# Two-layer graph network with Gaussian relations and one routed expert per batch

A Trainium2 kernel in raw Bass, and a series of changes to it. Each change is traced through the code, then its result is given.

The kernel runs 64 row tiles (8 batches of 8) through one software-pipelined loop that each engine follows with its own lag. The adjacency and feature tiles are loaded and transposed by DMAs from the sync queue, cut into high and low F16 planes by Pool, and weighted by ACT and DVE. PE forms the first layer's products, then `z_product` units nine iterations behind and `o_product` units thirteen behind, the latter with the expert plane that the router chose, loaded into `w_sel`. Results and first-layer rows are spilled to `out_spill` and `x1_spill`, fetched back into SBUF areas whose first use is over, scaled, transposed, normalised and stored. All order between engines and DMAs comes from explicit semaphores.

## The inputs

The reference program's inputs, by name, type and shape:

~~~text
x: float32 [8, 1024, 512]
adj: float32 [8, 1024, 1024]
L0_gnn_mean_relation: float32 [4]
L0_gnn_precision_relation: float32 [4]
L0_gnn_W: float32 [4, 128, 512]
L1_gnn_router_w: float32 [512, 4]
L1_gnn_router_b: float32 [4]
L1_gnn_expert_w: float32 [4, 512, 512]
L1_gnn_bn_gamma: float32 [4, 512]
L1_gnn_bn_beta: float32 [4, 512]
~~~

## The kernel

This version passes the check below. Parts that the changes do not touch are left out, as marked.

~~~python
from contextlib import ExitStack
import concourse.bass as bass
from concourse import mybir
ALU = mybir.AluOpType
ACT = mybir.ActivationFunctionType
F32 = mybir.dt.float32
F16 = mybir.dt.float16
I32 = mybir.dt.int32
AX_X = mybir.AxisListType.X
P = 128
LN_EPS = 1e-5
BN_EPS = 1e-5
SUM_SCALE = 2.0 ** 60
X_SCALE = 2.0 ** 4
W0_SCALE = 2.0 ** 8
ADJ_SCALE = 2.0 ** 10
X1_SCALE = 2.0 ** 8
OUT_EPS = LN_EPS * X1_SCALE ** 2
Z_SCALE = 2.0
W_SCALE = 2.0 ** 8
SOLO = 2
OTHERS = (0, 1, 3)
COLUMN = {0: 0, 1: 1, 3: 2, 2: 3}
ADJ_RING = 3
X_RING = 10
RING = 6
Z_LAG = 9
O_LAG = 13
def wait(eng, sem, value):
    if value > 0:
        eng.wait_ge(sem, value)
def gnn_program(nc, x, adj, mean_rel, prec_rel, w0, router_w, router_b, expert_w, gamma, beta, x1_spill,
                out_spill, w_planes, out):
    NB, NR, D = x.shape
    NK = mean_rel.shape[0]
    E = expert_w.shape[0]
    T = NR // P
    C = D // P
    G = 4
    HALF = NR // 2
    TILES = NB * T
    KW = D // NK
    LAST = TILES + O_LAG + 2
    KEPT = TILES - O_LAG - 1
    assert KEPT == TILES - 2 * T + 2
    assert T == 8 and C == 4 and NK == 4 and HALF == 512 and KW == P and E == 4
    with ExitStack() as ctx:
        def sb(name, shape, dt=F32):
            return ctx.enter_context(nc.sbuf_tensor(name, shape, dt))
        def sem(name):
            return ctx.enter_context(nc.semaphore(name))
        def sems(name, n):
            return [sem(f"{name}{i}") for i in range(n)]
        adj_in = sb("adj_in", [P, ADJ_RING, NR])
        x_in = sb("x_in", [P, X_RING, D])
        adjT = sb("adjT", [P, 2, 2, T, NR], F16)
        x1p = sb("x1p", [P, 2, 2, T, D], F16)
        w_sel = sb("w_sel", [P, 2, C, D], F16)
        w0T = sb("w0T", [P, 2, C, D], F16)
        x_turn = sb("x_turn", [P, 2, 2, 2, C, P], F16)
        adj_cut = sb("adj_cut", [P, 2, 2, NR], F16)
        wgt = sb("wgt", [P, 2, NK - 1, NR])
        zT = sb("zT", [P, 2, 2, C, HALF], F16)
        o_stage = sb("o_stage", [P, 2, HALF])
        ident = sb("ident", [P, P])
        ones = sb("ones", [1, P])
        ones_h = sb("ones_h", [P, 2], F16)
        neg_mu = sb("neg_mu", [P, NK])
        two_var = sb("two_var", [P, NK])
# ... lines 70 to 103 left out
        ps_t = ctx.enter_context(nc.psum_tensor("ps_t", [P, 2, 512], F32))
        ps_z = ctx.enter_context(nc.psum_tensor("ps_z", [P, 2, 512], F32))
        ps_h = ctx.enter_context(nc.psum_tensor("ps_h", [P, 2, 512], F32))
        ps_o = ctx.enter_context(nc.psum_tensor("ps_o", [P, 512], F32))
        ps_s = ctx.enter_context(nc.psum_tensor("ps_s", [P, 512], F32))
# ... lines 109 to 115 left out
        gauss_landed, router_landed, bn_landed = sem("gauss_landed"), sem("router_landed"), sem("bn_landed")
        pe_h, pe_z, pe_o = (sem(f"pe_{k}") for k in ("h", "z", "o"))
        pe_mean, pe_score, pe_w0, pe_hot, pe_back = (sem(f"pe_{k}") for k in ("mean", "score", "w0", "hot", "back"))
        act_sq, act_w, act_solo = (sem(f"act_{k}") for k in ("sq", "w", "solo"))
# ... lines 120 to 134 left out
        pool_as, pool_ah, pool_al = (sem(f"pool_{k}") for k in ("as", "ah", "al"))
        pool_xs, pool_xh, pool_xl = (sem(f"pool_{k}") for k in ("xs", "xh", "xl"))
        pool_neg, pool_x1, pool_1h, pool_1l = (sem(f"pool_{k}") for k in ("neg", "x1", "1h", "1l"))
        o_back, x1_back, y_stored = (sems(name, RING) for name in ("o_back", "x1_back", "y_stored"))
        xT, x_cut = x_turn[:, 0], x_turn[:, 1]
        def flat(tensor, names):
            return tensor.rearrange(f"p {names} -> p ({names})")
        PART = T * D // 2
        wgt_flat = flat(wgt[:], "a k n")
        adjT_flat = flat(adjT[:], "a h t n").bitcast(F32)
        x1p_flat = flat(x1p[:], "a h t n").bitcast(F32)
        zT_flat = flat(zT[:], "a h c n").bitcast(F32)
        def part(whole, i, at=0):
            return whole[:, at + i * PART:at + (i + 1) * PART]
        def parts(whole, i):
            return [part(whole, i), part(whole, i + 1)]
        r_mv = adj_in[:, 2, 0:8 * T].rearrange("p (i t s) -> p i t s", i=4, s=2)
        r_neg, r_std, r_nmr, r_lnv = (adj_in[:, 2, k * 4 * T:(k + 1) * 4 * T].rearrange("p (i t) -> p i t", i=4) for k in (2, 3, 4, 5))
        FIRST_KEPT = (TILES - T) % X_RING
        assert FIRST_KEPT + G == X_RING
        o_areas = [parts(wgt_flat, 1),
                   [part(wgt_flat, 0), flat(adj_cut[:], "a h n").bitcast(F32)],
                   [flat(x_turn[:], "s a h c n").bitcast(F32), flat(w0T[:], "a c n").bitcast(F32)],
                   parts(adjT_flat, 2),
                   parts(adjT_flat, 4),
                   [part(x1p_flat, 3), flat(w_sel[:], "a c n").bitcast(F32)]]
        y_areas = [None,
                   parts(adjT_flat, 0),
                   parts(x1p_flat, 0),
                   [part(flat(adj_in[:], "a n"), 0), part(x1p_flat, 2)],
                   parts(adjT_flat, 6),
                   parts(zT_flat, 0)]
        o_buf = [[h.rearrange("p (a c n) -> p a c n", a=2, c=C // 2) for h in o] for o in o_areas]
# ... lines 168 to 170 left out
        def o_chunk(i, k):
            return o_buf[i][k // 2][:, :, k % 2, :]
        def o_part(i, k, half, columns=slice(0, HALF)):
            return o_buf[i][k // 2][:, half, k % 2, columns]
        def o_rows(n, k, t):
            half, at = t // G, t % G
            return o_part(n % RING, k, half, slice(at * P, (at + 1) * P) if n == 0 else slice(at, HALF, G))
        def rows_of(x, n):
            return x.rearrange("b (g t p) n -> b g p t n" if n == 0 else "b (g p t) n -> b g p t n", g=2, p=P)[batch_of(n)]
        o_lines = out_spill.rearrange("b w r -> b (w r)").rearrange("b (h p a c n) -> b h p a c n", h=2, p=P, a=2, c=C // 2)
        def y_row(i, t):
            return y_buf[i][t // G][:, t % G, :]
        early_in = flat(adjT[:, 1], "h t n").bitcast(F32).rearrange("p (e n) -> p e n", e=E)
        late_in = flat(w_sel[:], "a c n").bitcast(F32)
        plane_buf = [flat(x1p[:, 1], "h t n").rearrange("p (e a n) -> p e a n", e=2, a=2),
                     flat(zT[:], "a h c n").rearrange("p (e a n) -> p e a n", e=2, a=2)]
        def planes(e):
            return plane_buf[e // 2][:, e % 2]
        def expert_in(e):
            return early_in[:, e, :] if e < E - 1 else late_in
        def expert_half(i):
            return i // 2, slice(i % 2 * C * D // 2, (i % 2 + 1) * C * D // 2)
        w0_banks = [ps_z[:, 0, :], ps_z[:, 1, :], ps_o[:], ps_s[:]]
        w0_in = wgt_flat[:, 3 * NR:3 * NR + NK * D].rearrange("p (k d) -> p k d", k=NK)
        ps_y = [ps_t[:, 0, :], ps_t[:, 1, :], ps_h[:, 0, :], ps_h[:, 1, :]]
        def batch_of(n):
            return NB - 1 - n if n < 2 else n - 2
        def landed(sems_, n):
            return sems_[n % RING], n // RING * 32 + (32 if n % RING else 0)
        END_ROWS = NB * T - G
        def even_rows(j):
            return (j + 1) // 2 if j <= END_ROWS else END_ROWS // 2 + j - END_ROWS
        def is_even(j):
            return j % 2 == 0 or j >= END_ROWS
        BY_POOL = (2, 5)
        DVE_COLS, ACT_COLS = slice(0, 2 * P), slice(2 * P, HALF)
        def affine_done(n):
            if n in BY_POOL:
                return pool_affine, C * (BY_POOL.index(n) + 2)
            return act_affine, C * (n + 1 - sum(m < n for m in BY_POOL))
        def landed_o(n):
            return o_back[n % RING], 32 if n < RING else 64 + (32 if n % RING else 0)
        def std_group(n, half):
            return n + 1 + (half if n == 0 else 1) + (half if n == NB - 1 else 0)
        def second_bank(u):
            return u > KEPT + 2 and u % 2 == 1
        FLUSH = TILES - T + Z_LAG
        def z_unit(n):
            if n <= Z_LAG + 2:
                return ((), (0,), (1, 2))[n - Z_LAG] if n >= Z_LAG else ()
            return range(n - Z_LAG, min(TILES, n - Z_LAG + 1))
        def o_units(n):
            u = n - O_LAG
            if n == FLUSH:
                return range(u, TILES - T)
            if FLUSH < n < TILES - T + O_LAG:
                return range(0)
            return range(max(0, u), min(TILES, u + 1))
        def z_ahead_of_o(n):
            return z_taken_first(n) or (n - O_LAG) % T == 0
        def z_taken_first(n):
            return n in (FLUSH - 1, TILES - 1 + Z_LAG)
        def ps_out(u):
            return ps_t[:, 0, :] if second_bank(u) else ps_o[:]
        def out_unit(u):
            half, k = u % T // G, u % G
            if u >= KEPT:
                return o_part(0 if u // T == NB - 1 else 1, k, half)
            return o_stage[:, k % 2, :]
        BN_VAR, BN_DONE, BN_ALL = 16, 21, 23
        block = ctx.enter_context(nc.Block())
        @block.sync
        def _(sp):
            adj_tiles = adj.rearrange("b (t p) n -> (b t) p n", p=P)
            x_tiles = x.rearrange("b (t p) n -> (b t) p n", p=P)
            x1_pairs = x1_spill.rearrange("b (g t p) n -> (b g) p t n", t=2, p=P)
            def load_adj(m):
                wait(sp, act_solo, m - ADJ_RING + 1)
                sp.dma_start(adj_in[:, m % ADJ_RING, :], adj_tiles[m]).then_inc(adj_landed[m % ADJ_RING], 16)
            def load_x(m):
                if m >= X_RING:
                    pair = (m - X_RING) // 2
                    sp.wait_ge(x1_stored[pair % 5], 16 * (pair // 5 + 1))
                    sp.wait_ge(pool_1l, m - X_RING + 1)
                sp.dma_start(x_in[:, m % X_RING, :], x_tiles[m]).then_inc(x_landed[m % X_RING], 16)
            def turn_adj(m):
                b, t = m // T, m % T
                if m == T:
                    sp.wait_ge(dve_wlo, 2 * (E - 1))
                if t == 0:
                    wait(sp, pe_z, (b - 2) * T + G)
                if t == G:
                    wait(sp, pe_z, (b - 2) * T + T)
                sp.wait_ge(pool_al, m + 1)
                sp.dma_start_transpose(adjT[:, b % 2, :, :, t * P:(t + 1) * P].rearrange("p h t n -> p (h t) n"),
                                       flat(adj_cut[:, m % 2], "h n")).then_inc(adj_turned[m % 2], 16)
            def turn_x(m):
                wait(sp, pe_h, m - 1)
                sp.wait_ge(pool_xl, m + 1)
                sp.dma_start_transpose(xT[:, m % 2].rearrange("p h c n -> p (h c) n"),
                                       flat(x_cut[:, m % 2], "h c n")).then_inc(x_turned[m % 2], 16)
            def load_expert(e):
                sp.dma_start(expert_in(e).rearrange("p (c k) -> p c k", c=C),
                             expert_w.rearrange("e (c p) k -> e p c k", p=P)[e]).then_inc(experts_landed[e], 16)
            def fetch_o(n):
                i, b = n % RING, batch_of(n)
                if n == 1:
                    sp.wait_ge(dve_ws, NK * (TILES - 1))
                    for k in range(2):
                        sp.wait_ge(o_stored[k], KEPT // 2 * 16)
                        sp.dma_start(o_part(i, k, 0), o_lines[b, 0, :, 0, k, :]).then_inc(o_back[i], 16)
                elif 1 < n < NB:
                    if n == 2:
                        sp.wait_ge(pe_h, TILES)
                    elif n == 3:
                        sp.wait_ge(pe_z, TILES - T)
                    elif n == 4:
                        sp.wait_ge(pe_z, TILES)
                    elif n == 5:
                        sp.wait_ge(pe_o, TILES)
                    for k in range(2):
                        sp.wait_ge(o_stored[k], (b + 1) * T * 8)
                    if n >= RING:
                        for half in range(2):
                            sp.wait_ge(pe_back, (n - RING) * T + (half + 1) * G)
                            for h in range(2):
                                sp.dma_start(o_buf[i][h][:, half], o_lines[b, h, :, half]).then_inc(o_back[i], 16)
                        return
                    for h in range(2):
                        sp.dma_start(o_buf[i][h], o_lines[b, h]).then_inc(o_back[i], 16)
            def store_y(n):
                for g in range(2):
                    dst = rows_of(out, n)[g]
                    if n == NB - 1 and g == 1:
                        sp.wait_ge(dve_out, G // 2)
                        sp.dma_start(dst[:, 0:G // 2], y_buf[n][g][:, 0:G // 2]).then_inc(y_stored[n % RING], 16)
                        sp.wait_ge(act_out, G + G // 2)
                        sp.dma_start(dst[:, G // 2:G], y_buf[n][g][:, G // 2:G]).then_inc(y_stored[n % RING], 16)
                        continue
                    if n == NB - 2 and g == 1:
                        sp.wait_ge(act_out, G)
                    else:
                        sp.wait_ge(pool_out, n * T + (g + 1) * G - (G if n == NB - 1 else 0))
                    sp.dma_start(dst, y_buf[n][g]).then_inc(y_stored[n % RING], 16)
            def fetch_x1(n):
                i, b = n % RING, batch_of(n)
                if n >= RING:
                    sp.wait_ge(pe_back, (n - RING + 3) * T)
                elif n == 5:
                    sp.wait_ge(pe_o, TILES)
                elif n == 3:
                    sp.wait_ge(act_solo, TILES)
                elif n in (1, 2):
                    sp.wait_ge(pe_z, TILES - T)
                for pair in range(b * G, (b + 1) * G):
                    sp.wait_ge(x1_stored[pair % 5], 16 * (pair // 5 + 1))
                for g in range(2):
                    if n == 3 and g == 1:
                        sp.wait_ge(pe_z, TILES)
                    src = rows_of(x1_spill, n)[g]
                    sp.dma_start(y_buf[n][g], src).then_inc(x1_back[i], 16)
            sp.dma_start(two_var[:], prec_rel.rearrange("(o k) -> o k", o=1).broadcast_to([P, NK])).then_inc(gauss_landed, 16)
            load_adj(0)
            load_x(0)
            sp.dma_start(w0_in, w0.rearrange("n o d -> o n d")).then_inc(w0_landed, 16)
            load_adj(1)
            load_x(1)
            load_x(2)
            load_expert(0)
# ... lines 340 to 344 left out
            for n in range(LAST):
                b, u = n // T, n - O_LAG
                if n % 2 == 0 and 0 <= n - 4 < TILES - T:
                    pair = (n - 4) // 2
                    sp.wait_ge(pool_x1, 2 * pair + 2)
                    at = 2 * pair % X_RING
                    sp.dma_start(x1_pairs[pair], x_in[:, at:at + 2, :]).then_inc(x1_stored[pair % 5], 16)
                if n + 2 < TILES:
                    load_adj(n + 2)
                if n + 3 < TILES:
                    load_x(n + 3)
                if u % T == 0 and 0 <= u < TILES:
                    m = u // T
                    if m == NB - 1:
                        for i in range(1, 3):
                            fetch_o(i)
                            fetch_x1(i)
                        fetch_o(3)
                    sp.wait_ge(dve_route, m + 1)
                    wait(sp, pe_o, u)
                    if u == 0:
                        sp.wait_ge(planes_stored, 16 * E)
                    e = sp.value_load(sc_int[0:1, m % 2:m % 2 + 1], min_val=0, max_val=E - 1)
                    sp.dma_start(w_sel[:], w_planes[e]).then_inc(w_landed, 16)
                if n in (3, 5, 7, 9):
                    e = (n - 3) // 2
                    sp.wait_ge(dve_wlo, 2 * e + 2)
                    sp.dma_start(w_planes[e].rearrange("p a c k -> p a (c k)"), planes(e)).then_inc(planes_stored, 16)
                if n + 1 < TILES:
                    turn_adj(n + 1)
                if 0 <= u - 1 < KEPT:
                    half, k = (u - 1) % T // G, (u - 1) % G
                    sp.wait_ge(act_o, u)
                    dst = o_lines[(u - 1) // T, k // 2, :, half, k % 2, :]
                    sp.dma_start(dst, o_stage[:, k % 2, :]).then_inc(o_stored[k % 2], 16)
                if n + 2 < TILES:
                    turn_x(n + 2)
                if n in (0, 2, 4):
                    load_expert(n // 2 + 1)
                if n == 7:
                    with nc.allow_non_contiguous_dma("two small transposed tables"):
                        for k in range(C):
                            sp.dma_start(gamT[:, :, k], gamma[:, k * P:(k + 1) * P].rearrange("e p -> p e")).then_inc(bn_landed, 16)
                            sp.dma_start(betT[:, :, k], beta[:, k * P:(k + 1) * P].rearrange("e p -> p e")).then_inc(bn_landed, 16)
            fetch_x1(3)
            for n in range(4, RING):
                fetch_o(n)
                fetch_x1(n)
            fetch_o(6)
            store_y(0)
            fetch_o(7)
            store_y(1)
            fetch_x1(6)
            store_y(2)
            fetch_x1(7)
            for n in range(3, NB):
                store_y(n)
            for i in range(RING):
                sp.wait_ge(y_stored[i], len(range(i, NB, RING)) * 32 + (16 if i == (NB - 1) % RING else 0))
        @block.gpsimd
        def _(pool):
            g = nc.gpsimd
            def cut_adj(m):
                tile, cut = adj_in[:, m % ADJ_RING, :], adj_cut[:, m % 2]
                pool.wait_ge(adj_landed[m % ADJ_RING], 16 * (m // ADJ_RING + 1))
                if m == 0:
                    pool.wait_ge(dve_as, 1)
                else:
                    g.tensor_scalar(tile, tile, ADJ_SCALE, 1.0, ALU.mult, ALU.mult).then_inc(pool_as, 1)
                    pool.wait_ge(pool_as, m)
                wait(pool, adj_turned[m % 2], 16 * (m // 2))
                g.tensor_scalar(cut[:, 0, :], tile, 1.0, 1.0, ALU.mult, ALU.mult).then_inc(pool_ah, 1)
                pool.wait_ge(pool_ah, m + 1)
                g.tensor_tensor(cut[:, 1, :], tile, cut[:, 0, :], ALU.subtract).then_inc(pool_al, 1)
            def cut_x(m):
                tile, cut = x_in[:, m % X_RING, :], x_cut[:, m % 2].rearrange("p h c n -> p h (c n)")
                pool.wait_ge(x_landed[m % X_RING], 16 * (m // X_RING + 1))
                g.tensor_scalar(tile, tile, X_SCALE, 1.0, ALU.mult, ALU.mult).then_inc(pool_xs, 1)
                pool.wait_ge(pool_xs, m + 1)
                wait(pool, x_turned[m % 2], 16 * (m // 2))
                g.tensor_scalar(cut[:, 0, :], tile, 1.0, 1.0, ALU.mult, ALU.mult).then_inc(pool_xh, 1)
                pool.wait_ge(pool_xh, m + 1)
                g.tensor_tensor(cut[:, 1, :], tile, cut[:, 0, :], ALU.subtract).then_inc(pool_xl, 1)
            def norm_pair(p):
# ... lines 429 to 437 left out
                for m in (2 * p, 2 * p + 1):
# ... lines 439 to 443 left out
                    if t == 0:
                        wait(pool, pe_z, (b - 1) * T)
                        if b == 1:
                            pool.wait_ge(planes_stored, 16 * E)
# ... lines 448 to 478 left out
            def minus_mean(n, first, last):
                at, even, odd = n % 4, slice(first, last, 2), slice(first + 1, last, 2)
                pool.wait_ge(dve_mv2, even_rows(n * T + last))
                g.tensor_scalar(r_neg[:, at, even], r_mv[:, at, even, 0], -1.0, 1.0, ALU.mult, ALU.mult).then_inc(pool_small, 1)
                pool.wait_ge(dve_y2, n * T + last)
                g.tensor_scalar(r_neg[:, at, odd], r_mv[:, at, odd, 0], -1.0 / D, 1.0, ALU.mult, ALU.mult).then_inc(pool_small, 1)
                smalls[0] += 2
                pool.wait_ge(pool_small, smalls[0])
            def minus_mean_over_std(n, first, last):
                at, rows = n % 4, slice(first, last)
                g.tensor_tensor(r_nmr[:, at, rows], r_neg[:, at, rows], r_std[:, at, rows], ALU.mult).then_inc(pool_nmr, 1)
            def norm_rows(n, rows):
                for t in rows:
                    row = y_row(n, t)
                    g.tensor_scalar(row, row, r_neg[:, n % 4, t:t + 1], r_std[:, n % 4, t:t + 1],
                                    ALU.add, ALU.mult).then_inc(pool_out, 1)
            def affine(n):
                i, b = n % RING, batch_of(n)
                for k in range(C):
                    block = o_part(i, k, 1) if n == 0 else o_chunk(i, k)
                    g.tensor_scalar(block, block, b_sb[:, b, k:k + 1],
                                    b_sb[:, b, C + k:C + k + 1], ALU.mult, ALU.add).then_inc(pool_affine, 1)
# ... lines 501 to 525 left out
        def _(act):
# ... lines 527 to 530 left out
            def load_spread(k):
                act.reg_load(spread[k], spread_of[0:1, k:k + 1].bitcast(I32))
            def square(n, k, to):
                s.activation(to, adj_in[:, n % ADJ_RING, :], ACT.Square, bias=neg_mu[:, k:k + 1],
                             scale=spread[k]).then_inc(act_sq, 1)
            def weigh_others(n):
                act.wait_ge(act_sq, NK * n + NK - 1)
                w = flat(wgt[:, n % 2], "k n")
                s.activation(w, w, ACT.Exp, scale=-1.0).then_inc(act_w, 1)
            def weigh_solo(n):
                act.wait_ge(act_sq, NK * n + NK)
                wait(act, dve_ws, NK * n - 1)
                s.activation(tot, adj_in[:, n % ADJ_RING, :], ACT.Exp, scale=-1.0).then_inc(act_solo, 1)
            def sum_reciprocal(m):
                act.wait_ge(dve_tot, 3 * m + 3)
                s.activation(tot, tot, ACT.Ln, scale=SUM_SCALE).then_inc(act_ln, 1)
                act.wait_ge(act_ln, m + 1)
                s.activation(tot, tot, ACT.Exp, scale=-1.0).then_inc(act_rec, 1)
            def take_z(n):
                for u in z_unit(n):
                    half, k = u % T // G, u % G
                    act.wait_ge(pe_z, u + 1)
                    if k == 0:
                        wait(act, pe_o, u - G)
                    if u == 0:
                        act.wait_ge(planes_stored, 16 * E)
                    s.activation(zT[:, 0, half, k, :], ps_z[:, u % 2, :], ACT.Copy,
                                 scale=Z_SCALE / (ADJ_SCALE * X1_SCALE)).then_inc(act_z, 1)
            def take_o(n):
                for u in o_units(n):
                    k = u % G
                    act.wait_ge(pe_o, u + 1)
                    if u >= KEPT:
                        act.wait_ge(dve_ws, NK * (TILES if u // T == NB - 1 else TILES - 1))
                        for j in range(2):
                            act.wait_ge(adj_turned[j], 16 * TILES // 2)
                    else:
                        wait(act, o_stored[k % 2], u // 2 * 16)
                        wait(act, dve_ostat, u - 1)
                    if u == TILES - 1:
                        act.wait_ge(dve_ostat, TILES)
                    s.activation(out_unit(u), ps_out(u), ACT.Copy).then_inc(act_o, 1)
            for n in range(LAST):
                if n < TILES:
                    wait(act, pool_as, n)
                    wait(act, dve_ws, NK * (n - 1))
                    if n == 1:
                        act.wait_ge(pe_w0, C)
# ... lines 579 to 581 left out
                    for j, k in enumerate(OTHERS):
                        if n == 0:
                            load_spread(k)
                        square(n, k, wgt[:, n % 2, j, :])
                if 1 <= n <= 2 * E:
                    e, part_ = expert_half(n - 1)
                    act.wait_ge(experts_landed[e], 16)
                    s.activation(planes(e)[:, 0, part_], expert_in(e)[:, part_], ACT.Copy, scale=W_SCALE).then_inc(act_whi, 1)
                if z_taken_first(n - 1):
                    take_z(n - 1)
                take_o(n - 1)
                if not z_taken_first(n - 1):
                    take_z(n - 1)
                if 0 <= n - 1 < TILES:
                    sum_reciprocal(n - 1)
                if n < TILES:
                    weigh_others(n)
                    act.wait_ge(pool_al, n + 1)
                    if n == 0:
                        load_spread(SOLO)
                    square(n, SOLO, adj_in[:, n % ADJ_RING, :])
                    weigh_solo(n)
                if n == 0:
                    for c in range(C):
                        act.wait_ge(pe_w0, c + 1)
                        s.activation(w0T[:, 0, c, :], w0_banks[c], ACT.Copy, scale=W0_SCALE).then_inc(act_w0, 1)
            act.wait_ge(dve_bn, BN_VAR)
# ... lines 609 to 612 left out
            def affine(n, chunks):
                i, b = n % RING, batch_of(n)
                if n == 1:
                    act.wait_ge(dve_bn, BN_ALL)
                if n < 2:
                    act.wait_ge(act_o, TILES)
                if n > 0:
                    act.wait_ge(*landed_o(n))
                for k in chunks:
                    block = o_part(i, k, 0, ACT_COLS) if n == 0 else o_chunk(i, k)
                    s.activation(block, block, ACT.Identity,
                                 bias=b_sb[:, b, C + k:C + k + 1], scale=b_sb[:, b, k:k + 1]).then_inc(act_affine, 1)
            def odd_squares(n, h):
                for t in (h * G + 1, h * G + 3):
                    k = n * G + t // 2
                    act.wait_ge(dve_y2, n * T + t + 1)
                    wait(act, act_ssq, k - 1)
                    s.activation(ps_z[:, k % 2, :], y_row(n, t), ACT.Square, bias=r_mv[:, n % 4, t, 0:1],
                                 scale=-float(D), accum_out=r_mv[:, n % 4, t, 1:2]).then_inc(act_ssq, 1)
            def norm(n, rows):
                for t in rows:
                    row = y_row(n, t)
                    s.activation(row, row, ACT.Identity, bias=r_nmr[:, n % 4, t:t + 1],
                                 scale=r_std[:, n % 4, t:t + 1]).then_inc(act_out, 1)
            lns = [0]
            def inverse_std(n, first, last):
                at = n % 4
                groups = [(slice(first, last), 1.0)]
                if n * T + last <= END_ROWS:
                    groups = [(slice(first, last, 2), 1.0), (slice(first + 1, last, 2), float(D) ** -3)]
                    act.wait_ge(act_ssq, n * G + last // 2)
                act.wait_ge(dve_mv2, even_rows(n * T + last))
                for rows, scale in groups:
                    s.activation(r_lnv[:, at, rows], r_mv[:, at, rows, 1], ACT.Ln, bias=eps_out, scale=scale).then_inc(act_lnv, 1)
                lns[0] += len(groups)
                act.wait_ge(act_lnv, lns[0])
                s.activation(r_std[:, at, first:last], r_lnv[:, at, first:last], ACT.Exp, scale=-0.5).then_inc(act_std, 1)
# ... lines 650 to 670 left out
        def _(dve):
# ... lines 672 to 678 left out
            def split_w0():
                for c in range(C):
                    dve.wait_ge(act_w0, c + 1)
                    v.scalar_tensor_tensor(out=w0T[:, 1, c, :], in0=w0_banks[c], scalar=W0_SCALE, in1=w0T[:, 0, c, :],
                                           op0=ALU.mult, op1=ALU.subtract).then_inc(dve_w0, 1)
                dve.wait_ge(router_landed, 32)
                dve.wait_ge(pool_const, 3)
                v.tensor_scalar(iota_f[:], iota_i[:], 1.0 / E, None, ALU.mult).then_inc(dve_w0, 1)
                dve.wait_ge(dve_w0, C)
                v.tensor_scalar(sc_place, iota_i[:], 1.0 / E, None, ALU.mult).then_inc(dve_w0, 1)
            done = [0]
            def then(ins):
                done[0] += 1
                ins.then_inc(dve_bn, 1)
                dve.wait_ge(dve_bn, done[0])
            def expert_shares():
                dve.wait_ge(pe_hot, 1)
                then(v.tensor_copy(hot[:], ps_s[:, 64:64 + NB * E].rearrange("p (b e) -> p b e", b=NB)))
                then(v.tensor_reduce(e_cnt[:], hot[:].rearrange("p b e -> p e b"), AX_X, ALU.add))
                then(v.tensor_scalar(e_cnt[:], e_cnt[:], 1.0 / NR, None, ALU.max))
                then(v.reciprocal(e_cnt[:], e_cnt[:]))
                for b in range(NB):
                    last = v.tensor_tensor(hot_part[:, b, :], hot[:, b, :], e_cnt[:], ALU.mult)
                then(last)
                dve.wait_ge(bn_landed, 16 * 2 * C)
                v.tensor_scalar(betT[:], betT[:], X1_SCALE, None, ALU.mult)
                then(v.tensor_scalar(gamT[:], gamT[:], X1_SCALE, None, ALU.mult))
# ... lines 706 to 743 left out
            def low_z(u):
                dve.wait_ge(act_z, u + 1)
                half, k = u % T // G, u % G
                v.scalar_tensor_tensor(out=zT[:, 1, half, k, :], in0=ps_z[:, u % 2, :],
                                       scalar=Z_SCALE / (ADJ_SCALE * X1_SCALE), in1=zT[:, 0, half, k, :],
                                       op0=ALU.mult, op1=ALU.subtract).then_inc(dve_z, 1)
            def y_stats(m):
                dve.wait_ge(dve_y, m + 1)
                v.bn_stats(y_stat[:, m % 2, :], x_in[:, m % X_RING, :]).then_inc(dve_stat, 1)
            def y_mean_var(m):
                dve.wait_ge(dve_stat, m + 1)
                wait(dve, pool_x1, m // 2 * 2 - 2)
                v.memset(pad, 0.0)
                v.bn_aggr(y_mv[:, m // 2 % 2, m % 2, :], y_stat[:, m % 2, :]).then_inc(dve_mv, 1)
            def o_stats(u):
                b, half, k = u // T, u % T // G, u % G
                if u == TILES - 1:
                    dve.wait_ge(pe_o, u + 1)
                else:
                    dve.wait_ge(act_o, u + 1)
                v.bn_stats(o_stat[:, b % 2, k, half, :], ps_out(u) if u == TILES - 1 else out_unit(u)).then_inc(dve_ostat, 1)
                chunks = range(C) if k == 3 else ()
                if b == NB - 1:
# ... lines 767 to 804 left out
            def sum_of_two(n, j):
                if n not in range(TILES):
                    return
                if j == 0:
                    dve.wait_ge(act_w, n + 1)
                    dve.wait_ge(act_solo, n + 1)
                wait(dve, dve_tot, 3 * n + j if j else 0)
                v.tensor_tensor(tot, tot, wgt[:, n % 2, j, :], ALU.add).then_inc(dve_tot, 1)
            for n in range(LAST):
                if 0 <= n - 2 < TILES:
                    y_stats(n - 2)
                if n != FLUSH:
                    for u in z_unit(n - 1):
                        low_z(u)
                if 0 <= n - 2 < TILES:
                    y_mean_var(n - 2)
                for u in o_units(n - 1):
                    o_stats(u)
                if 1 <= n <= 2 * E:
                    e, part_ = expert_half(n - 1)
                    dve.wait_ge(act_whi, n)
                    v.scalar_tensor_tensor(out=planes(e)[:, 1, part_], in0=expert_in(e)[:, part_], scalar=W_SCALE,
                                           in1=planes(e)[:, 0, part_], op0=ALU.mult, op1=ALU.subtract).then_inc(dve_wlo, 1)
                if n % T == 3 and 0 < n // T <= NB:
                    b = n // T - 1
                    dve.wait_ge(pe_mean, b + 1)
# ... lines 831 to 833 left out
                if 0 <= n - 1 < TILES:
                    row_sums(n - 1)
                    if n == FLUSH - 1:
                        for u in z_unit(n):
                            low_z(u)
                else:
# ... lines 840 to 871 left out
            def batch_shares(first, last):
                count = last - first
                prod = bn_a[:, 0:count * 2 * C * E].rearrange("p (b k e) -> p b k e", k=2 * C, e=E)
                of_expert = e_sb[:].rearrange("p e k -> p k e").rearrange("p (o k) e -> p o k e", o=1)
                of_batch = hot[:, first:last, :].rearrange("p b (o e) -> p b o e", o=1)
                then(v.tensor_tensor(prod, of_expert.broadcast_to([P, count, 2 * C, E]),
                                     of_batch.broadcast_to([P, count, 2 * C, E]), ALU.mult))
                then(v.tensor_reduce(b_sb[:, first:last, :], prod, AX_X, ALU.add))
# ... lines 880 to 888 left out
            def tail_stats(j):
                d = even_rows(j)
                dve.wait_ge(dve_y2, j + 1)
                wait(dve, dve_mv2, d - 1)
                v.bn_stats(y_stat[:, d % 2, :], y_row(j // T, j % T)).then_inc(dve_stat2, 1)
            def tail_mean_var(j):
                d = even_rows(j)
                dve.wait_ge(dve_stat2, d + 1)
                if j == NB * T - 1:
                    dve.wait_ge(dve_mv2, d)
                v.memset(pad, 0.0)
                v.bn_aggr(r_mv[:, j // T % 4, j % T, :], y_stat[:, d % 2, :]).then_inc(dve_mv2, 1)
            dve.wait_ge(pool_1l, TILES)
            dve.wait_ge(dve_mv, TILES)
            for j in range(NB * T + 2):
                if j < NB * T:
                    n, t = j // T, j % T
                    if t == 0:
                        wait(dve, *landed(x1_back, n))
                    row = y_row(n, t)
                    if t == 0:
                        wait(dve, pool_out, (n - 3) * T)
                    dve.wait_ge(pe_back, j + 1)
                    if is_even(j):
# ... lines 913 to 929 left out
        def _(pe):
            te = nc.tensor
            PRODUCTS = ((0, 0), (0, 1), (1, 0))
# ... lines 933 to 938 left out
            pe.wait_ge(dve_w0, C + 2)
            def mean(b, half):
                for c in range(C):
                    for t in range(half * G, (half + 1) * G):
                        for side in range(2):
                            at = half * C + c
                            last = te.matmul(ps_s[:, at:at + 1], x1p[:, b % 2, side, t, c * P:(c + 1) * P], ones_h[:, 0:1],
                                             start=(t % G + side == 0), stop=(t % G == G - 1 and side == 1))
                return last
            def h_product(n):
                pe.wait_ge(x_turned[n % 2], 16 * (n // 2 + 1))
                wait(pe, dve_y, n - 1)
                for c in range(C):
                    for i, (left, right) in enumerate(PRODUCTS):
                        last = te.matmul(ps_h[:, n % 2, :], xT[:, n % 2, left, c, :], w0T[:, right, c, :],
                                         start=(c + i == 0), stop=(c == C - 1 and i == 2))
                last.then_inc(pe_h, 1)
            def z_product(u):
                b, half, k = u // T, u % T // G, u % G
                if k == 0:
                    for j in range(2):
                        pe.wait_ge(adj_turned[j], 16 * (u + G) // 2)
                wait(pe, dve_z, u - 1)
                for t in range(T):
                    if u % T == 0:
                        pe.wait_ge(pool_1l, u + t + 1)
                    for i, (left, right) in enumerate(PRODUCTS):
                        last = te.matmul(ps_z[:, u % 2, :], x1p[:, b % 2, left, t, k * P:(k + 1) * P],
                                         adjT[:, b % 2, right, t, half * HALF:(half + 1) * HALF],
                                         start=(t + i == 0), stop=(t == T - 1 and i == 2))
                last.then_inc(pe_z, 1)
                if u % T == 0:
                    mean(b, 1).then_inc(pe_mean, 1)
            def o_product(u):
                half, k = u % T // G, u % G
                if u % T == 0:
                    pe.wait_ge(w_landed, 16 * (u // T + 1))
                if k == 0:
                    pe.wait_ge(dve_z, u + G)
                if second_bank(u):
                    pe.wait_ge(dve_ws, NK * TILES)
                wait(pe, act_o, u - 1 if u > KEPT + 2 else u)
                for c in range(C):
                    for i, (left, right) in enumerate(PRODUCTS):
                        last = te.matmul(ps_out(u), w_sel[:, left, c, k * P:(k + 1) * P], zT[:, right, half, c, :],
                                         start=(c + i == 0), stop=(c == C - 1 and i == 2))
                last.then_inc(pe_o, 1)
            for n in range(LAST):
                if n % T == 4 and 0 < n // T <= NB:
                    b = n // T - 1
                    pe.wait_ge(dve_sumT, 2 * b + 2)
# ... lines 990 to 1007 left out
                if n % T == 6 and 0 <= n - 6 < TILES:
                    b = n // T
                    pe.wait_ge(pool_1l, b * T + G)
                    wait(pe, dve_route, b)
                    mean(b, 0)
            for n in range(NB):
                for t in range(T):
# ... lines 1015 to 1020 left out
                    if n > 0 and t == 0:
                        pe.wait_ge(*affine_done(n))
                    wait(pe, dve_y2, n * T + t - 3)
                    for c in range(C):
                        last = te.transpose(ps_y[t % 4][:, c * P:(c + 1) * P], o_rows(n, c, t),
                                            ident[:])
                    last.then_inc(pe_back, 1)
_INS = ['x', 'adj', 'L0_gnn_mean_relation', 'L0_gnn_precision_relation', 'L0_gnn_W', 'L1_gnn_router_w',
        'L1_gnn_router_b', 'L1_gnn_expert_w', 'L1_gnn_bn_gamma', 'L1_gnn_bn_beta']
def kernel(**inputs):
# ... lines 1031 to 1036 left out
    for name in _INS:
        a = _np.ascontiguousarray(inputs[name])
        arrays[f"in_{name}_dram"] = a
        args.append(nc.dram_tensor(f"in_{name}_dram", a.shape, _mybir.dt.from_np(a.dtype), kind="ExternalInput").ap())
    nb, rows, width = inputs['x'].shape
    x1_spill = nc.dram_tensor("x1_spill", (nb, rows, width), F32, kind="Internal").ap()
    out_spill = nc.dram_tensor("out_spill", (nb, width, rows), F32, kind="Internal").ap()
    out = nc.dram_tensor("out_0_dram", (nb, rows, width), F32, kind="ExternalOutput").ap()
    experts, _, wide = inputs['L1_gnn_expert_w'].shape
    w_planes = nc.dram_tensor("w_planes", (experts, 128, 2, width // 128, wide), _mybir.dt.float16, kind="Internal").ap()
# ... lines 1047 to 1050 left out
~~~

## The check

Each version is built for the chip and then run in the instruction-level simulator with its race detector on. The run must end, and the outputs must be finite and agree with the reference within bounds. A version can fail by a data race (a PSUM bank conflict among them), a semaphore race, a deadlock, NaN or inf, wrong values, a read of memory that it has not written, or a refusal by the build. The simulator fills memory that was never written with NaN and refuses most reads of bytes that still belong to an earlier tile.

## Change 1, to the kernel above

~~~diff
--- before.py
+++ after.py
@@ -361,8 +361,8 @@
                             fetch_x1(i)
                         fetch_o(3)
                     sp.wait_ge(dve_route, m + 1)
-                    wait(sp, pe_o, u)
-                    if u == 0:
+                    wait(sp, pe_o, u + 1)
+                    if m == 0:
                         sp.wait_ge(planes_stored, 16 * E)
                     e = sp.value_load(sc_int[0:1, m % 2:m % 2 + 1], min_val=0, max_val=E - 1)
                     sp.dma_start(w_sel[:], w_planes[e]).then_inc(w_landed, 16)
@@ -387,9 +387,9 @@
                             sp.dma_start(gamT[:, :, k], gamma[:, k * P:(k + 1) * P].rearrange("e p -> p e")).then_inc(bn_landed, 16)
                             sp.dma_start(betT[:, :, k], beta[:, k * P:(k + 1) * P].rearrange("e p -> p e")).then_inc(bn_landed, 16)
             fetch_x1(3)
-            for n in range(4, RING):
-                fetch_o(n)
-                fetch_x1(n)
+            fetch_x1(4)
+            fetch_o(5)
+            fetch_x1(5)
             fetch_o(6)
             store_y(0)
             fetch_o(7)
~~~

The change makes each `w_sel` load in the sync loop wait for `pe_o` at `u + 1` instead of `u`, and writes the loop over `n` = 4 and 5 out as single fetch calls. Two things are to be checked: whether `pe_o` can reach `u + 1` before that `w_sel` load is issued, and whether every `o_buf` area and its `o_back` count are still filled by a `fetch_o` call.

`u` is `n - O_LAG`, so SP reaches the load for batch 0 at `n` = 13 with `u` = 0. There `wait(sp, pe_o, u + 1)` is a real wait for `pe_o` at 1. That count comes from `last.then_inc(pe_o, 1)`, at the end of `o_product(0)`. Since `u % T == 0`, `o_product(0)` opens with `pe.wait_ge(w_landed, 16 * (u // T + 1))`, a wait for 16. The 16 is added by `sp.dma_start(w_sel[:], w_planes[e]).then_inc(w_landed, 16)`, which stands below the `pe_o` wait in the same SP iteration. SP holds the load until unit 0 is done, PE holds unit 0 until the load has landed, and both counts stay at 0.

The written-out calls are `fetch_x1(4)`, `fetch_o(5)` and `fetch_x1(5)`; areas 1 to 3 are filled in the `m == NB - 1` block, and `fetch_o(6)` and `fetch_o(7)` follow. `fetch_o(4)` has lost its call, while ACT's `affine` for `n` = 4 waits for `o_back[4]` at 32. This second fault lies behind the main loop, which SP never leaves, so the circle at `n` = 13 is met first.

Verdict: it deadlocks.

Result: the version deadlocked.

~~~text
DeadlockException: Deadlock detected!
simulate(): machine quiescent with 13 timeline(s) still parked — deadlock:
  Core 0: PE waits for SP, SP waits for PE.
  Core 0: PE is stuck at I-7488 (EventSemaphore, just before kernel.py:983): w_landed (Sem124) is 0 and must be >= 16. SP I-234 (DMACopy, kernel.py:368) would add 16, but comes 5 instructions after I-220, where SP is stuck; 7 more instructions would add to it.
  Core 0: SP is stuck at I-220 (EventSemaphore, just before kernel.py:367): pe_o (Sem136) is 0 and must be >= 1. PE I-7500 (Matmult, kernel.py:983) would add 1, but comes 12 instructions after I-7488, where PE is stuck; 63 more instructions would add to it.
  Core 0: ACT is stuck at I-30
~~~

## Change 2, to the kernel above

~~~diff
--- before.py
+++ after.py
@@ -361,8 +361,8 @@
                             fetch_x1(i)
                         fetch_o(3)
                     sp.wait_ge(dve_route, m + 1)
-                    wait(sp, pe_o, u)
-                    if u == 0:
+                    wait(sp, pe_o, u + 1)
+                    if m == 0:
                         sp.wait_ge(planes_stored, 16 * E)
                     e = sp.value_load(sc_int[0:1, m % 2:m % 2 + 1], min_val=0, max_val=E - 1)
                     sp.dma_start(w_sel[:], w_planes[e]).then_inc(w_landed, 16)
@@ -375,7 +375,7 @@
                 if 0 <= u - 1 < KEPT:
                     half, k = (u - 1) % T // G, (u - 1) % G
                     sp.wait_ge(act_o, u)
-                    dst = o_lines[(u - 1) // T, k // 2, :, half, k % 2, :]
+                    dst = out_spill.rearrange("b (c p) n -> b c p n", p=P)[(u - 1) // T, k, :, half * HALF:(half + 1) * HALF]
                     sp.dma_start(dst, o_stage[:, k % 2, :]).then_inc(o_stored[k % 2], 16)
                 if n + 2 < TILES:
                     turn_x(n + 2)
~~~

The change raises the `pe_o` wait before each `w_sel` load from `u` to `u + 1`, and stores `o_stage` into `out_spill` through a chunk-by-row view instead of `o_lines`. Two things are to be checked: whether `pe_o` can reach `u + 1` before that load is issued, and whether the addresses written in `out_spill` are those from which `fetch_o` reads the same unit.

The load for batch 0 belongs to SP's iteration `n` = 13, where `u` = 0. With the new line SP waits there for `pe_o` at 1. PE adds that 1 on the last matmul of `o_product(0)`, and `o_product(0)` begins with `pe.wait_ge(w_landed, 16 * (u // T + 1))`, that is 16. The DMA into `w_sel` that adds 16 to `w_landed` is issued only after SP's wait. So SP waits for unit 0, unit 0 waits for the load, and the load waits for SP: `pe_o` and `w_landed` both remain 0.

The new store view puts chunk `k`, partition p, at element 131072k + 1024p + 512·`half` of a batch. `fetch_o` still reads through `o_lines`, where the same unit lies at 262144·(`k // 2`) + 2048p + 1024·`half` + 512·(`k % 2`). Element 512 is written as chunk 0, half 1, and read as chunk 1, half 0, so the spilled units come back mixed. This second fault needs a first store at `u` = 1, iteration 14, and SP stops in iteration 13.

Verdict: it deadlocks.

Result: the version deadlocked.

~~~text
DeadlockException: Deadlock detected!
simulate(): machine quiescent with 13 timeline(s) still parked — deadlock:
  Core 0: PE waits for SP, SP waits for PE.
  Core 0: PE is stuck at I-7493 (EventSemaphore, just before kernel.py:983): w_landed (Sem124) is 0 and must be >= 16. SP I-234 (DMACopy, kernel.py:368) would add 16, but comes 5 instructions after I-220, where SP is stuck; 7 more instructions would add to it.
  Core 0: SP is stuck at I-220 (EventSemaphore, just before kernel.py:367): pe_o (Sem136) is 0 and must be >= 1. PE I-7505 (Matmult, kernel.py:983) would add 1, but comes 12 instructions after I-7493, where PE is stuck; 63 more instructions would add to it.
  Core 0: ACT is stuck at I-30
~~~

## Change 3, to the kernel above

~~~diff
--- before.py
+++ after.py
@@ -327,7 +327,7 @@
                 for g in range(2):
                     if n == 3 and g == 1:
                         sp.wait_ge(pe_z, TILES)
-                    src = rows_of(x1_spill, n)[g]
+                    src = x1_spill.rearrange("b (g t p) n -> b g p t n", g=2, p=P)[b, g]
                     sp.dma_start(y_buf[n][g], src).then_inc(x1_back[i], 16)
             sp.dma_start(two_var[:], prec_rel.rearrange("(o k) -> o k", o=1).broadcast_to([P, NK])).then_inc(gauss_landed, 16)
             load_adj(0)
@@ -353,16 +353,16 @@
                     load_adj(n + 2)
                 if n + 3 < TILES:
                     load_x(n + 3)
-                if u % T == 0 and 0 <= u < TILES:
-                    m = u // T
+                if (u + 1) % T == 0 and 0 <= u + 1 < TILES:
+                    m = (u + 1) // T
                     if m == NB - 1:
                         for i in range(1, 3):
                             fetch_o(i)
                             fetch_x1(i)
                         fetch_o(3)
                     sp.wait_ge(dve_route, m + 1)
-                    wait(sp, pe_o, u)
-                    if u == 0:
+                    wait(sp, pe_o, u + 1)
+                    if m == 0:
                         sp.wait_ge(planes_stored, 16 * E)
                     e = sp.value_load(sc_int[0:1, m % 2:m % 2 + 1], min_val=0, max_val=E - 1)
                     sp.dma_start(w_sel[:], w_planes[e]).then_inc(w_landed, 16)
~~~

The change makes `fetch_x1` read `x1_spill` with one row order for all batches, and issues each `w_sel` load one iteration earlier behind `pe_o` at `u + 1`. Two things are to be checked: whether the rows in `y_buf` match those that `o_rows` and `store_y` use for each batch, and whether `dve_route` and `pe_o` can reach their counts at the earlier place.

`x1_pairs` writes `x1_spill` in natural row order, and `fetch_x1` runs only for `n` from 1 up. For those batches `o_rows` takes `slice(at, HALF, G)`, so the transpose for slot t puts node 512g + 4p + t on partition p. `store_y` writes partition p, slot t through `rows_of(out, n)`, whose `(g p t)` order is again row 512g + 4p + t. The new source view is `(g t p)`, which loads row 512g + 128t + p into that place of `y_buf`. The two agree only where 3p = 127t, at t = 0, p = 0 and t = 3, p = 127: two rows of 512. Output row 4, for example, is built on the first-layer row 1. No count changes, so nothing stops the run.

The load for batch m moves to iteration 8m + 12 and waits for `pe_o` at 8m, the units up to 8m - 1 that read the old `w_sel`. Held back meanwhile are `turn_adj(8m + 13)`, `turn_x(8m + 14)` and the store of unit 8m - 2, none of which those units read. The rows of seven batches are mismatched, and the output is wrong.

Verdict: it gives wrong values.

Result: the version gave wrong values.

~~~text
output 0 (8, 1024, 512): relative error 1.136e+00 (under 2e-2 is asked for); farthest at (2, 764, 288): -4.787008285522461 for 4.573363780975342
~~~

## Change 4, to the kernel above

~~~diff
--- before.py
+++ after.py
@@ -53,7 +53,7 @@
             return [sem(f"{name}{i}") for i in range(n)]
         adj_in = sb("adj_in", [P, ADJ_RING, NR])
         x_in = sb("x_in", [P, X_RING, D])
-        adjT = sb("adjT", [P, 2, 2, T, NR], F16)
+        adjT = sb("adjT", [P, 2, 2, 2, T, HALF], F16)
         x1p = sb("x1p", [P, 2, 2, T, D], F16)
         w_sel = sb("w_sel", [P, 2, C, D], F16)
         w0T = sb("w0T", [P, 2, C, D], F16)
@@ -141,7 +141,7 @@
             return tensor.rearrange(f"p {names} -> p ({names})")
         PART = T * D // 2
         wgt_flat = flat(wgt[:], "a k n")
-        adjT_flat = flat(adjT[:], "a h t n").bitcast(F32)
+        adjT_flat = flat(adjT[:], "a g h t n").bitcast(F32)
         x1p_flat = flat(x1p[:], "a h t n").bitcast(F32)
         zT_flat = flat(zT[:], "a h c n").bitcast(F32)
         def part(whole, i, at=0):
@@ -180,7 +180,7 @@
         o_lines = out_spill.rearrange("b w r -> b (w r)").rearrange("b (h p a c n) -> b h p a c n", h=2, p=P, a=2, c=C // 2)
         def y_row(i, t):
             return y_buf[i][t // G][:, t % G, :]
-        early_in = flat(adjT[:, 1], "h t n").bitcast(F32).rearrange("p (e n) -> p e n", e=E)
+        early_in = flat(adjT[:, 1], "g h t n").bitcast(F32).rearrange("p (e n) -> p e n", e=E)
         late_in = flat(w_sel[:], "a c n").bitcast(F32)
         plane_buf = [flat(x1p[:, 1], "h t n").rearrange("p (e a n) -> p e a n", e=2, a=2),
                      flat(zT[:], "a h c n").rearrange("p (e a n) -> p e a n", e=2, a=2)]
@@ -219,6 +219,8 @@
             if n <= Z_LAG + 2:
                 return ((), (0,), (1, 2))[n - Z_LAG] if n >= Z_LAG else ()
             return range(n - Z_LAG, min(TILES, n - Z_LAG + 1))
+        def z_halves(n):
+            return z_unit(n)[:1], z_unit(n)[1:]
         def o_units(n):
             u = n - O_LAG
             if n == FLUSH:
@@ -262,7 +264,7 @@
                 if t == G:
                     wait(sp, pe_z, (b - 2) * T + T)
                 sp.wait_ge(pool_al, m + 1)
-                sp.dma_start_transpose(adjT[:, b % 2, :, :, t * P:(t + 1) * P].rearrange("p h t n -> p (h t) n"),
+                sp.dma_start_transpose(adjT[:, b % 2, t // G, :, :, t % G * P:(t % G + 1) * P].rearrange("p h t n -> p (h t) n"),
                                        flat(adj_cut[:, m % 2], "h n")).then_inc(adj_turned[m % 2], 16)
             def turn_x(m):
                 wait(sp, pe_h, m - 1)
@@ -285,7 +287,7 @@
                     elif n == 3:
                         sp.wait_ge(pe_z, TILES - T)
                     elif n == 4:
-                        sp.wait_ge(pe_z, TILES)
+                        sp.wait_ge(pe_z, TILES - G)
                     elif n == 5:
                         sp.wait_ge(pe_o, TILES)
                     for k in range(2):
@@ -326,6 +328,7 @@
                     sp.wait_ge(x1_stored[pair % 5], 16 * (pair // 5 + 1))
                 for g in range(2):
                     if n == 3 and g == 1:
+                        fetch_o(4)
                         sp.wait_ge(pe_z, TILES)
                     src = rows_of(x1_spill, n)[g]
                     sp.dma_start(y_buf[n][g], src).then_inc(x1_back[i], 16)
@@ -353,16 +356,16 @@
                     load_adj(n + 2)
                 if n + 3 < TILES:
                     load_x(n + 3)
-                if u % T == 0 and 0 <= u < TILES:
-                    m = u // T
+                if (u + 1) % T == 0 and 0 <= u + 1 < TILES:
+                    m = (u + 1) // T
                     if m == NB - 1:
                         for i in range(1, 3):
                             fetch_o(i)
                             fetch_x1(i)
                         fetch_o(3)
                     sp.wait_ge(dve_route, m + 1)
-                    wait(sp, pe_o, u)
-                    if u == 0:
+                    wait(sp, pe_o, u + 1)
+                    if m == 0:
                         sp.wait_ge(planes_stored, 16 * E)
                     e = sp.value_load(sc_int[0:1, m % 2:m % 2 + 1], min_val=0, max_val=E - 1)
                     sp.dma_start(w_sel[:], w_planes[e]).then_inc(w_landed, 16)
@@ -546,8 +549,8 @@
                 s.activation(tot, tot, ACT.Ln, scale=SUM_SCALE).then_inc(act_ln, 1)
                 act.wait_ge(act_ln, m + 1)
                 s.activation(tot, tot, ACT.Exp, scale=-1.0).then_inc(act_rec, 1)
-            def take_z(n):
-                for u in z_unit(n):
+            def take_z(units):
+                for u in units:
                     half, k = u % T // G, u % G
                     act.wait_ge(pe_z, u + 1)
                     if k == 0:
@@ -588,14 +591,15 @@
                     act.wait_ge(experts_landed[e], 16)
                     s.activation(planes(e)[:, 0, part_], expert_in(e)[:, part_], ACT.Copy, scale=W_SCALE).then_inc(act_whi, 1)
                 if z_taken_first(n - 1):
-                    take_z(n - 1)
+                    take_z(z_halves(n - 1)[0])
                 take_o(n - 1)
                 if not z_taken_first(n - 1):
-                    take_z(n - 1)
+                    take_z(z_halves(n - 1)[0])
                 if 0 <= n - 1 < TILES:
                     sum_reciprocal(n - 1)
                 if n < TILES:
                     weigh_others(n)
+                    take_z(z_halves(n - 1)[1])
                     act.wait_ge(pool_al, n + 1)
                     if n == 0:
                         load_spread(SOLO)
@@ -814,7 +818,7 @@
                 if 0 <= n - 2 < TILES:
                     y_stats(n - 2)
                 if n != FLUSH:
-                    for u in z_unit(n - 1):
+                    for u in (*z_halves(n - 2)[1], *z_halves(n - 1)[0]):
                         low_z(u)
                 if 0 <= n - 2 < TILES:
                     y_mean_var(n - 2)
@@ -964,7 +968,7 @@
                         pe.wait_ge(pool_1l, u + t + 1)
                     for i, (left, right) in enumerate(PRODUCTS):
                         last = te.matmul(ps_z[:, u % 2, :], x1p[:, b % 2, left, t, k * P:(k + 1) * P],
-                                         adjT[:, b % 2, right, t, half * HALF:(half + 1) * HALF],
+                                         adjT[:, b % 2, half, right, t, :],
                                          start=(t + i == 0), stop=(t == T - 1 and i == 2))
                 last.then_inc(pe_z, 1)
                 if u % T == 0:
~~~

The change regroups `adjT` by output half, splits z units through `z_halves`, loads `w_sel` one iteration earlier, and calls `fetch_o(4)` inside `fetch_x1(3)` behind a lower `pe_z` count. Two things are to be checked: whether `z_product` has finished with `adjT` parts 4 and 5 at `TILES - G`, and whether `o_buf[4]` is fetched exactly once, before `affine` works on it.

In the new shape one half of one batch slot of `adjT` is 2·8·512 F16, or 4096 F32, which is two parts of `PART` = 2048. Parts 4 and 5 are therefore `adjT[:, 1, 0]`, half 0 of the odd batches. Batch 7 reads it last, in units 56 to 59, and `pe_z` at `TILES - G` = 60 counts all four, so the lower count is enough.

`fetch_x1(3)` now calls `fetch_o(4)` at `g == 1`. The loop `for n in range(4, RING):` is still there and calls `fetch_o(4)` again. Each call waits for `pe_z` 60 and `o_stored` 192, then issues two DMAs from `o_lines[2, h]` into parts 4 and 5. Neither waits for `o_back[4]`. Both use SP's queue, and the Trainium skill, "DMA: Bandwidth & Descriptors", states that a later DMA on the same queue may finish its write before an earlier one. The second write of part 4 is thus unordered against the first: a data race on `adjT`. A chip is exposed too, since `affine` starts in place at `o_back[4]` = 32 and the second copy can overwrite scaled values.

Verdict: it fails with a data race.

Result: the version failed with a data race.

~~~text
RaceCondition: Single-core race (core 0)
WRITE(adjT) without proper synchronization with prior op WRITE(adjT) that updates o_back4 to 16, but this WRITE only waited on o_back4 >= 0. Both are SDMA packets (numbered per (queue, engine) ring, over the whole run, in the order their producers registered them): prior is packets on HWDGE queue of SP (qSPDynamicHW) engines 0,1,2,3,4,5,6,7,8,9,10,11,12,13,14,15 (#373 on engine 0); current is packets on HWDGE queue of SP (qSPDynamicHW) engines 0,1,2,3,4,5,6,7,8,9,10,11,12,13,14,15 (#376 on engine 0): same ring (engine 0), but no packet from #373 up to (not including) #376 carries DMB or WB, an [cut]
[cut]
~~~

## Change 5, to the kernel above

~~~diff
--- before.py
+++ after.py
@@ -53,7 +53,7 @@
             return [sem(f"{name}{i}") for i in range(n)]
         adj_in = sb("adj_in", [P, ADJ_RING, NR])
         x_in = sb("x_in", [P, X_RING, D])
-        adjT = sb("adjT", [P, 2, 2, T, NR], F16)
+        adjT = sb("adjT", [P, 2, 2, 2, T, HALF], F16)
         x1p = sb("x1p", [P, 2, 2, T, D], F16)
         w_sel = sb("w_sel", [P, 2, C, D], F16)
         w0T = sb("w0T", [P, 2, C, D], F16)
@@ -141,7 +141,7 @@
             return tensor.rearrange(f"p {names} -> p ({names})")
         PART = T * D // 2
         wgt_flat = flat(wgt[:], "a k n")
-        adjT_flat = flat(adjT[:], "a h t n").bitcast(F32)
+        adjT_flat = flat(adjT[:], "a g h t n").bitcast(F32)
         x1p_flat = flat(x1p[:], "a h t n").bitcast(F32)
         zT_flat = flat(zT[:], "a h c n").bitcast(F32)
         def part(whole, i, at=0):
@@ -180,7 +180,7 @@
         o_lines = out_spill.rearrange("b w r -> b (w r)").rearrange("b (h p a c n) -> b h p a c n", h=2, p=P, a=2, c=C // 2)
         def y_row(i, t):
             return y_buf[i][t // G][:, t % G, :]
-        early_in = flat(adjT[:, 1], "h t n").bitcast(F32).rearrange("p (e n) -> p e n", e=E)
+        early_in = flat(adjT[:, 1], "g h t n").bitcast(F32).rearrange("p (e n) -> p e n", e=E)
         late_in = flat(w_sel[:], "a c n").bitcast(F32)
         plane_buf = [flat(x1p[:, 1], "h t n").rearrange("p (e a n) -> p e a n", e=2, a=2),
                      flat(zT[:], "a h c n").rearrange("p (e a n) -> p e a n", e=2, a=2)]
@@ -219,6 +219,8 @@
             if n <= Z_LAG + 2:
                 return ((), (0,), (1, 2))[n - Z_LAG] if n >= Z_LAG else ()
             return range(n - Z_LAG, min(TILES, n - Z_LAG + 1))
+        def z_halves(n):
+            return z_unit(n)[:1], z_unit(n)[1:]
         def o_units(n):
             u = n - O_LAG
             if n == FLUSH:
@@ -262,7 +264,7 @@
                 if t == G:
                     wait(sp, pe_z, (b - 2) * T + T)
                 sp.wait_ge(pool_al, m + 1)
-                sp.dma_start_transpose(adjT[:, b % 2, :, :, t * P:(t + 1) * P].rearrange("p h t n -> p (h t) n"),
+                sp.dma_start_transpose(adjT[:, b % 2, t // G, :, :, t % G * P:(t % G + 1) * P].rearrange("p h t n -> p (h t) n"),
                                        flat(adj_cut[:, m % 2], "h n")).then_inc(adj_turned[m % 2], 16)
             def turn_x(m):
                 wait(sp, pe_h, m - 1)
@@ -285,9 +287,9 @@
                     elif n == 3:
                         sp.wait_ge(pe_z, TILES - T)
                     elif n == 4:
+                        sp.wait_ge(pe_z, TILES - G)
+                    elif n == 5:
                         sp.wait_ge(pe_z, TILES)
-                    elif n == 5:
-                        sp.wait_ge(pe_o, TILES)
                     for k in range(2):
                         sp.wait_ge(o_stored[k], (b + 1) * T * 8)
                     if n >= RING:
@@ -297,6 +299,8 @@
                                 sp.dma_start(o_buf[i][h][:, half], o_lines[b, h, :, half]).then_inc(o_back[i], 16)
                         return
                     for h in range(2):
+                        if n == 5 and h == 1:
+                            sp.wait_ge(pe_o, TILES)
                         sp.dma_start(o_buf[i][h], o_lines[b, h]).then_inc(o_back[i], 16)
             def store_y(n):
                 for g in range(2):
@@ -326,6 +330,7 @@
                     sp.wait_ge(x1_stored[pair % 5], 16 * (pair // 5 + 1))
                 for g in range(2):
                     if n == 3 and g == 1:
+                        fetch_o(4)
                         sp.wait_ge(pe_z, TILES)
                     src = rows_of(x1_spill, n)[g]
                     sp.dma_start(y_buf[n][g], src).then_inc(x1_back[i], 16)
@@ -387,9 +392,9 @@
                             sp.dma_start(gamT[:, :, k], gamma[:, k * P:(k + 1) * P].rearrange("e p -> p e")).then_inc(bn_landed, 16)
                             sp.dma_start(betT[:, :, k], beta[:, k * P:(k + 1) * P].rearrange("e p -> p e")).then_inc(bn_landed, 16)
             fetch_x1(3)
-            for n in range(4, RING):
-                fetch_o(n)
-                fetch_x1(n)
+            fetch_x1(4)
+            fetch_o(5)
+            fetch_x1(5)
             fetch_o(6)
             store_y(0)
             fetch_o(7)
@@ -546,8 +551,8 @@
                 s.activation(tot, tot, ACT.Ln, scale=SUM_SCALE).then_inc(act_ln, 1)
                 act.wait_ge(act_ln, m + 1)
                 s.activation(tot, tot, ACT.Exp, scale=-1.0).then_inc(act_rec, 1)
-            def take_z(n):
-                for u in z_unit(n):
+            def take_z(units):
+                for u in units:
                     half, k = u % T // G, u % G
                     act.wait_ge(pe_z, u + 1)
                     if k == 0:
@@ -588,14 +593,15 @@
                     act.wait_ge(experts_landed[e], 16)
                     s.activation(planes(e)[:, 0, part_], expert_in(e)[:, part_], ACT.Copy, scale=W_SCALE).then_inc(act_whi, 1)
                 if z_taken_first(n - 1):
-                    take_z(n - 1)
+                    take_z(z_halves(n - 1)[0])
                 take_o(n - 1)
                 if not z_taken_first(n - 1):
-                    take_z(n - 1)
+                    take_z(z_halves(n - 1)[0])
                 if 0 <= n - 1 < TILES:
                     sum_reciprocal(n - 1)
                 if n < TILES:
                     weigh_others(n)
+                    take_z(z_halves(n - 1)[1])
                     act.wait_ge(pool_al, n + 1)
                     if n == 0:
                         load_spread(SOLO)
@@ -814,7 +820,7 @@
                 if 0 <= n - 2 < TILES:
                     y_stats(n - 2)
                 if n != FLUSH:
-                    for u in z_unit(n - 1):
+                    for u in (*z_halves(n - 2)[1], *z_halves(n - 1)[0]):
                         low_z(u)
                 if 0 <= n - 2 < TILES:
                     y_mean_var(n - 2)
@@ -964,7 +970,7 @@
                         pe.wait_ge(pool_1l, u + t + 1)
                     for i, (left, right) in enumerate(PRODUCTS):
                         last = te.matmul(ps_z[:, u % 2, :], x1p[:, b % 2, left, t, k * P:(k + 1) * P],
-                                         adjT[:, b % 2, right, t, half * HALF:(half + 1) * HALF],
+                                         adjT[:, b % 2, half, right, t, :],
                                          start=(t + i == 0), stop=(t == T - 1 and i == 2))
                 last.then_inc(pe_z, 1)
                 if u % T == 0:
~~~

The change regroups `adjT` by output half, splits z units through `z_halves`, moves `fetch_o(4)` into `fetch_x1(3)`, and lets `fetch_o(5)` start at an earlier count. Two things are to be checked: whether those fetches write `adjT` parts 4 and 5 and `x1p` part 3 only after their last reads, and whether `take_z` and `low_z` treat every unit once, in order.

Parts 4 and 5 are now `adjT[:, 1, 0]`, half 0 of odd batches, last read by units 56 to 59; `fetch_o(4)` waits for `pe_z` at 60. Parts 6 and 7 hold half 1, and `fetch_x1(4)` writes them after SP has passed `pe_z` 64 inside `fetch_x1(3)`. Part 3 of `x1p` is read by units 56 to 63 and by both `mean` calls of batch 7, issued before unit 63. The Trainium skill, "TensorE: Matmul & The Clock Gate", says matmuls complete in program order, so `pe_z` 64 covers them. The `w_sel` half waits for `pe_o` 64. `fetch_o(4)` has one call, and `o_back[4]` reaches 32.

`z_unit` gives two units only at 11: (1, 2). ACT takes unit 1 and later unit 2 in iteration 12, below `TILES`, and unit 3 in 13. DVE runs `low_z(1)` in 12, then 2 and 3 in 13. `z_product(4)` needs `dve_z` 3, which unit 2 supplies without unit 4. At `FLUSH` = 65 the skipped loop loses nothing: `z_halves(63)[1]` is empty, and unit 55 was taken at 64.

Verdict: it passes the check.

Result: the version passed the check.

## Change 6, on top of change 5

~~~diff
--- before.py
+++ after.py
@@ -289,7 +289,7 @@
                     elif n == 4:
                         sp.wait_ge(pe_z, TILES - G)
                     elif n == 5:
-                        sp.wait_ge(pe_z, TILES)
+                        sp.wait_ge(pe_o, TILES)
                     for k in range(2):
                         sp.wait_ge(o_stored[k], (b + 1) * T * 8)
                     if n >= RING:
@@ -299,8 +299,6 @@
                                 sp.dma_start(o_buf[i][h][:, half], o_lines[b, h, :, half]).then_inc(o_back[i], 16)
                         return
                     for h in range(2):
-                        if n == 5 and h == 1:
-                            sp.wait_ge(pe_o, TILES)
                         sp.dma_start(o_buf[i][h], o_lines[b, h]).then_inc(o_back[i], 16)
             def store_y(n):
                 for g in range(2):
@@ -358,16 +356,16 @@
                     load_adj(n + 2)
                 if n + 3 < TILES:
                     load_x(n + 3)
-                if u % T == 0 and 0 <= u < TILES:
-                    m = u // T
+                if (u + 1) % T == 0 and 0 <= u + 1 < TILES:
+                    m = (u + 1) // T
                     if m == NB - 1:
                         for i in range(1, 3):
                             fetch_o(i)
                             fetch_x1(i)
                         fetch_o(3)
                     sp.wait_ge(dve_route, m + 1)
-                    wait(sp, pe_o, u)
-                    if u == 0:
+                    wait(sp, pe_o, u + 1)
+                    if m == 0:
                         sp.wait_ge(planes_stored, 16 * E)
                     e = sp.value_load(sc_int[0:1, m % 2:m % 2 + 1], min_val=0, max_val=E - 1)
                     sp.dma_start(w_sel[:], w_planes[e]).then_inc(w_landed, 16)
~~~

The change puts both halves of `fetch_o(5)` behind `pe_o` at `TILES` again, and issues each `w_sel` load one loop iteration earlier behind `pe_o` at `u + 1`. Two things are to be checked: whether `pe_o` at `u + 1` covers the last read of the old `w_sel`, and whether `dve_route` and `pe_o` can advance while that iteration's `turn_adj`, `turn_x` and `o_stage` store are unissued.

The load for batch m now sits in iteration 8m + 12, where `u` = 8m - 1, and waits for `pe_o` at 8m. Each `o_product` adds 1 on its last matmul, and matmuls on PE complete in program order, so 8m counts units 0 to 8m - 1, every reader of the old `w_sel`. For m = 0 no `pe_o` wait is emitted; `w_sel` then holds expert 3, and `planes_stored` 64 includes the store issued behind `dve_wlo` 8, after its last read. `fetch_o(5)` writes `w_sel` behind `pe_o` 64.

Unissued at that point are `turn_adj(8m + 13)`, `turn_x(8m + 14)` and the store of unit 8m - 2. PE first needs them in z unit 8m + 12 and `h_product(8m + 14)`, and ACT in copying unit 8m. For m from 1 to 6, unit 8m - 1 needs unit 8m - 2 copied, whose `o_stored[0]` count ends with unit 8m - 4, stored in iteration 8m + 10. Routing of batch m starts from `z_product(8m)`, with adjacency tiles up to 8m + 3, and PE serves it at its iteration 8m + 12. At m = 7 none of the three is left to issue. No wait closes on itself.

Verdict: it passes the check.

Result: the version passed the check.

## Change 7, to the kernel above

~~~diff
--- before.py
+++ after.py
@@ -353,16 +353,16 @@
                     load_adj(n + 2)
                 if n + 3 < TILES:
                     load_x(n + 3)
-                if u % T == 0 and 0 <= u < TILES:
-                    m = u // T
+                if (u + 1) % T == 0 and 0 <= u + 1 < TILES:
+                    m = (u + 1) // T
                     if m == NB - 1:
                         for i in range(1, 3):
                             fetch_o(i)
                             fetch_x1(i)
                         fetch_o(3)
                     sp.wait_ge(dve_route, m + 1)
-                    wait(sp, pe_o, u)
-                    if u == 0:
+                    wait(sp, pe_o, u + 1)
+                    if m == 0:
                         sp.wait_ge(planes_stored, 16 * E)
                     e = sp.value_load(sc_int[0:1, m % 2:m % 2 + 1], min_val=0, max_val=E - 1)
                     sp.dma_start(w_sel[:], w_planes[e]).then_inc(w_landed, 16)
~~~

The change issues each batch's `w_sel` load, with the last batch's early fetches, one sync iteration earlier, behind `pe_o` at `u + 1`. Two things are to be checked: whether `pe_o` at `u + 1` covers every `o_product` that reads the old `w_sel`, and whether `dve_route` and `pe_o` can reach their counts while that iteration's `turn_adj`, `turn_x` and `o_stage` store are unissued.

Batch m's load is now reached at `n` = 8m + 12, where `u + 1` = 8m. The previous plane is read by units 8m - 8 to 8m - 1, and each adds 1 to `pe_o` on its last matmul. The Trainium skill, "TensorE: Matmul & The Clock Gate", says matmuls start and complete in program order, so 8m means all those reads are over. At m = 0 the condition `m == 0` keeps the `planes_stored` 64 wait, which lies behind the last use of expert 3 in `w_sel`.

The z units that need `turn_adj(8m + 13)` start at 8m + 12; `turn_x(8m + 14)` serves `h_product(8m + 14)`; the store of unit 8m - 2 frees `o_stage` for unit 8m. None feeds unit 8m - 1, nor `z_product(8m)` and its `mean`, from which batch m is routed. Before m = 7, the last store that unit 8m - 2 itself waits for is that of unit 8m - 4, issued at 8m + 10. For m = 7, at `n` = 68, the early fetches ask for `dve_ws` 252, `pe_h` 64, `pe_z` 56 and stores issued by `n` = 63, and no transpose or store remains in the loop. Every count is reachable.

Verdict: it passes the check.

Result: the version passed the check.
